# A change to a kernel

A Trainium2 kernel in raw Bass. Each change is traced through the code before it is run; then its result is given, and at the end why.

## The inputs

The reference program's inputs, by name, type and shape:

~~~text
L0_attn_x: float32 [8, 512, 128]
L0_attn_time_maa_x: float32 [1, 1, 128]
L0_attn_time_maa: float32 [4, 1, 1, 128]
L0_attn_time_maa_w1: float32 [128, 128]
L0_attn_time_maa_w2: float32 [4, 128, 32]
L0_attn_time_decay: float32 [1, 1, 128]
L0_attn_time_decay_w1: float32 [64, 128]
L0_attn_time_decay_w2: float32 [128, 64]
L0_attn_time_aaaaa: float32 [1, 1, 128]
L0_attn_time_aaa_w1: float32 [16, 128]
L0_attn_time_aaa_w2: float32 [128, 16]
L0_attn_time_kkk_w1: float32 [16, 128]
L0_attn_time_kkk_w2: float32 [128, 16]
L0_attn_gate_w1: float32 [128, 128]
L0_attn_gate_w2: float32 [128, 128]
L0_attn_time_misc_a: float32 [1, 1, 128]
L0_attn_ma_w1: float32 [16, 128]
L0_attn_ma_w2: float32 [128, 16]
L0_attn_time_misc_k: float32 [1, 1, 128]
L0_attn_mk_w1: float32 [16, 128]
L0_attn_mk_w2: float32 [128, 16]
L0_attn_receptance: float32 [128, 128]
L0_attn_key_w: float32 [128, 128]
L0_attn_value: float32 [128, 128]
L0_attn_output: float32 [128, 128]
L0_attn_ln_w: float32 [128]
L0_attn_ln_b: float32 [128]
L0_attn_time_faaaa: float32 [128]
L0_ffn_Wr: float32 [48, 128]
L0_ffn_W1: float32 [48, 4, 128, 128]
L0_ffn_b1: float32 [48, 4, 128]
L0_ffn_W2: float32 [48, 4, 128, 32]
L0_ffn_b2: float32 [48, 4, 32]
L1_attn_Wq: float32 [256, 128]
L1_attn_Wk: float32 [256, 128]
L1_attn_Wv: float32 [128, 128]
L1_attn_Wo: float32 [128, 128]
L1_ffn_Wg: float32 [128, 8]
L1_ffn_W1: float32 [8, 128, 512]
L1_ffn_b1: float32 [8, 512]
L1_ffn_W2: float32 [8, 512, 128]
L1_ffn_b2: float32 [8, 128]
L2_attn_qkv_w: float32 [128, 384]
L2_attn_qkv_b: float32 [384]
L2_attn_out_w: float32 [128, 128]
L2_attn_out_b: float32 [128]
L2_attn_g_attn: float32 [128]
L2_attn_b_attn: float32 [128]
L2_attn_g1: float32 [128]
L2_attn_b1: float32 [128]
L2_attn_g2: float32 [128]
L2_attn_b2: float32 [128]
L2_attn_w_ctx: float32 [128, 128]
L2_attn_w_x: float32 [128, 128]
L2_attn_b_inl: float32 [128]
L2_attn_ff_w1: float32 [128, 512]
L2_attn_ff_b1: float32 [512]
L2_attn_ff_w2: float32 [512, 128]
L2_attn_ff_b2: float32 [128]
L2_ffn_w1_w: float32 [512, 128]
L2_ffn_w1_s: float32 [512]
L2_ffn_w2_w: float32 [512, 128]
L2_ffn_w2_s: float32 [512]
L2_ffn_h1_w: float32 [512, 512]
L2_ffn_h1_s: float32 [512]
L2_ffn_h2_w: float32 [512, 512]
L2_ffn_h2_s: float32 [512]
L2_ffn_w3_w: float32 [128, 512]
L2_ffn_w3_s: float32 [128]
L3_attn_W_in: float32 [128, 812]
L3_attn_W_out: float32 [256, 128]
L3_attn_dt_bias: float32 [4]
L3_attn_B_bias: float32 [4, 128]
L3_attn_C_bias: float32 [4, 128]
L3_attn_B_norm_w: float32 [128]
L3_attn_C_norm_w: float32 [128]
L3_attn_D: float32 [4]
L3_ffn_Wq: float32 [128, 128]
L3_ffn_Wk: float32 [128, 128]
L3_ffn_Wv: float32 [128, 128]
L3_ffn_Wo: float32 [128, 128]
L3_ffn_Wff: float32 [128, 128]
~~~

## The kernel

This version passes the check below. Parts that the changes do not touch are left out, as marked.

~~~python
from contextlib import ExitStack
import numpy as np
import concourse.bass as bass
from concourse import mybir
F32 = mybir.dt.float32
BF16 = mybir.dt.bfloat16
U32 = mybir.dt.uint32
I32 = mybir.dt.int32
ALU = mybir.AluOpType
ACT = mybir.ActivationFunctionType
AX = mybir.AxisListType
B, T, C = 8, 512, 128
NT = B * T
NB = T // 128
E, CAP, S4 = 48, 128, 4
E1, CAP1, BITS = 8, 1024, 30
LANES = 2
def sems(nc, ctx, tag, names, lanes=1):
    made = {n: [nc.alloc_semaphore(f"{tag}_{n}{a}") for a in range(lanes)] for n in names.split()}
    ctx.callback(clear, nc, [s for lane in made.values() for s in lane])
    return made if lanes > 1 else {n: s[0] for n, s in made.items()}
# ... lines 22 to 24 left out
def norm_phase(nc, K, layer, src="X", dst="XN", gain=None, shift=None):
    X, XN, cst = K[src], K[dst], K["cst"]
    L = 4
    with ExitStack() as ctx:
        S = sems(nc, ctx, f"n{layer}", "mean cent sq var std rstd gained xn", L)
# ... lines 30 to 81 left out
M = T // 2
PAIRQ = 16
KK, PP, BB, KV, RR, VV, BON, GG, YV = 0, 2, 3, 5, 7, 9, 11, 13, 15
CP, USED, EARLY = 32, VV + 2, 96
def landing(tile):
    return tile[:, 0:USED * 8 * CP].rearrange("p (q n m) -> p q n m", n=8, m=CP)
def first_columns(sp, K, rows, sem, quantities=range(USED)):
    Qh = K["Qd"].rearrange("q b (h n) t -> q (b h) n t", n=8)
    for q in quantities:
        sp.dma_start(landing(K["SX"])[rows, q], Qh[q, rows, :, 0:CP]).then_inc(sem, 16)
def rwkv_pre_phase(nc, K):
    XN, cst, W, Qd = K["XN"], K["cst"], K["w0"], K["Qd"]
    with ExitStack() as ctx:
        S = sems(nc, ctx, "rp", "dots mm wide pairw corr pairs bb kv diff xxx mixps mix delta xf lowps low hips hev kksq z "
                 "lateps a ma mk nrm az ez lz w ew wm km f1 f2 k2 kn rn kkn b vps v k3 rk bonps q stored0 stored1", LANES)
        ps = ctx.enter_context(nc.psum_tensor("rp_ps", [128, LANES, 4, T], F32))
        sb = lambda name, n: ctx.enter_context(nc.sbuf_tensor("rp_" + name, [128, LANES, n, T], F32))
# ... lines 99 to 122 left out
        def _(v):
# ... lines 124 to 147 left out
            for i in range(IT):
# ... lines 149 to 201 left out
                for a in range(LANES):
                    v.wait_ge(S["km"][a], i + 1)
                    v.wait_ge(S["k2"][a], i + 1)
                    v.tensor_tensor(whole(q[a], KV), whole(q[a], KV), t[:, a, 1, :],
                                    ALU.mult).then_inc(S["k3"][a], 1)
                    v.wait_ge(S["k3"][a], i + 1)
                    v.scalar_tensor_tensor(out=t[:, a, 0, :], in0=whole(q[a], RR), scalar=W("faaaa"),
                                           in1=whole(q[a], KV), op0=ALU.mult, op1=ALU.mult).then_inc(S["rk"][a], 1)
                for a in range(LANES):
# ... lines 211 to 214 left out
                    v.tensor_tensor(whole(q[a], BON), ps[:, a, 1, :], whole(q[a], VV),
# ... lines 216 to 218 left out
        def _(g):
            for i in range(IT):
                t, ew, q = buffers(i)
                for a in range(LANES):
                    carried = q[a][:, KK + 1:RR + 1:RR - KK - 1, :]
                    w0, w1 = ew[:, a, 0, 0:M], ew[:, a, 0, M:T]
# ... lines 225 to 231 left out
                    g.tensor_tensor(split(t[:, a, 4, :]), twice(q[a][:, KV]), carried, ALU.mult).then_inc(S["mm"][a], 1)
                    g.wait_ge(S["ew"][a], i + 1)
                    g.tensor_tensor(split(t[:, a, 1, :]), twice(w0), carried, ALU.mult).then_inc(S["wide"][a], 1)
                    g.tensor_tensor(q[a][:, PP], w0, w1, ALU.mult)
                    g.wait_ge(S["mm"][a], i + 1)
                    g.wait_ge(S["rk"][a], i + 1)
                    g.tensor_tensor(q[a][:, BB], q[a][:, BB], w1, ALU.mult)
                    g.tensor_tensor(q[a][:, KV], q[a][:, KV], w1, ALU.mult).then_inc(S["pairw"][a], 1)
                for a in range(LANES):
# ... lines 241 to 245 left out
                    g.tensor_tensor(q[a][:, RR, 0:M - 1], t[:, a, 1, M + 1:T], t[:, a, 2, M + 1:T], ALU.add)
                    g.tensor_tensor(q[a][:, KV], q[a][:, KV], t[:, a, 3, 0:M], ALU.add).then_inc(S["pairs"][a], 1)
        @block.tensor
        def _(pe):
# ... lines 250 to 258 left out
            for i in range(IT):
# ... lines 260 to 268 left out
                for a in range(LANES):
                    pe.wait_ge(S["mix"][a], i + 1)
                    pe.wait_ge(S["corr"][a], i)
                    for f in range(4):
                        r = slice(32 * f, 32 * f + 32)
# ... lines 274 to 309 left out
        def _(act):
            for i in range(IT):
# ... lines 312 to 316 left out
                for a in range(LANES):
                    act.wait_ge(S["lowps"][a], i + 1)
                    act.wait_ge(S[f"stored{i % 2}"][a], 16 * (i // 2))
                    act.activation(whole(q[a], RR), ps[:, a, 0, :], ACT.Copy)
                    act.activation(t[:, a, 0, :], ps[:, a, 1, :], ACT.Tanh)
                    act.activation(t[0:32, a, 1, :], ps[0:32, a, 2, :], ACT.Tanh)
                    act.activation(t[32:64, a, 1, :], ps[32:64, a, 2, :], ACT.Copy)
                    act.activation(t[0:64, a, 2, :], ps[0:64, a, 3, :], ACT.Tanh)
                    act.activation(t[64:128, a, 2, :], ps[64:128, a, 3, :], ACT.Copy).then_inc(S["low"][a], 1)
                for a in range(LANES):
                    act.wait_ge(S["hips"][a], i + 1)
                    act.activation(whole(q[a], GG), ps[:, a, 0, :], ACT.Copy)
                    act.activation(whole(q[a], KV), ps[:, a, 1, :], ACT.Copy).then_inc(S["kv"][a], 1)
# ... lines 330 to 339 left out
                for a in range(LANES):
                    act.wait_ge(S["az"][a], i + 1)
                    act.activation(t[:, a, 0, :], t[:, a, 0, :], ACT.Exp, scale=-1.0).then_inc(S["ez"][a], 1)
# ... lines 343 to 347 left out
                for a in range(LANES):
                    act.wait_ge(S["nrm"][a], i + 1)
                    act.activation(xf[:, a, 1, :], xf[:, a, 1, :], ACT.Exp, scale=-0.5).then_inc(S["rn"][a], 1)
                for a in range(LANES):
# ... lines 352 to 358 left out
                    act.activation(whole(q[a], VV), ps[:, a, 0, :], ACT.Copy).then_inc(S["v"][a], 1)
        @block.sync
        def _(sp):
            for i in range(IT):
                t, ew, q = buffers(i)
                if i == IT - 1:
                    for n in range(2):
                        for a in range(LANES):
                            sp.wait_ge(S[f"stored{n}"][a], 16 * (IT // 2 - n))
                    first_columns(sp, K, slice(0, EARLY), early)
                    sp.wait_ge(early, 16 * USED)
                for a in range(LANES):
# ... lines 371 to 373 left out
                    sp.dma_start(Qd[:, i * LANES + a].rearrange("q c t -> c q t"), q[a]).then_inc(S[f"stored{i % 2}"][a], 16)
            for a in range(LANES):
                for n in range(2):
                    sp.wait_ge(S[f"stored{n}"][a], 16 * (IT // 2))
def scan_and_experts_phase(nc, K):
    cst, Xt, Acc, IDX, WGT, best, at = K["cst"], K["Xt"], K["Acc"], K["IDX"], K["WGT"], K["BEST"], K["AT"]
    w1d, w2d, b1d, b2d = K["A"]["e_w1"], K["A"]["e_w2"], K["A"]["e_b1"], K["A"]["e_b2"]
    Qd, Yd = K["Qd"], K["Yd"]
    N, V4 = 8, 4
    R = 64 + E
    Qh = Qd.rearrange("q b (h n) t -> q (b h) n t", n=N)
# ... lines 385 to 402 stand in the diff
        yo = yops[:, 0:2 * HP * N]
        y = ctx.enter_context(nc.sbuf_tensor("rs_y", [128, LANES, N, 2, CP], F32))
        atf = ctx.enter_context(nc.sbuf_tensor("ch_atf", [R, CAP], F32))
        t = ctx.enter_context(nc.sbuf_tensor("ch_t", [128, 2, R], F32))
        val = ctx.enter_context(nc.sbuf_tensor("ch_val", [128, E], F32))
        first = ctx.enter_context(nc.sbuf_tensor("ch_first", [128, E], F32))
        second = ctx.enter_context(nc.sbuf_tensor("ch_second", [128, E], F32))
        diff = ctx.enter_context(nc.sbuf_tensor("ch_diff", [128, E], F32))
        w = ctx.enter_context(nc.sbuf_tensor("ch_w", [E, CAP], F32))
        small = ctx.enter_context(nc.sbuf_tensor("ch_small", [E, 3], F32))
        X = sems(nc, ctx, "ex", "w fetched tps xgt hps h yps y added", EL)
        biases = sems(nc, ctx, "exb", "biases")["biases"]
        tps = ctx.enter_context(nc.psum_tensor("ex_tps", [128, T], F32))
        hps = ctx.enter_context(nc.psum_tensor("ex_hps", [128, 2, S4, CAP], F32))
        yps = ctx.enter_context(nc.psum_tensor("ex_yps", [128, 512], F32))
        w1 = ctx.enter_context(nc.sbuf_tensor("ex_w1", [128, EL, S4, 128], F32))
# ... lines 419 to 444 stand in the diff
            sp.dma_start(b1[:], b1d).then_inc(biases, 16)
            for s in range(LOTS // 2):
                a = s % LANES
                if s:
                    sp.wait_ge(S["laid"][a], s // LANES * 2)
                    for q in range(USED):
                        sp.dma_start(land[a][:, q], Qh[q, :, :, s * CP:(s + 1) * CP]).then_inc(S["loaded"][a], 16)
                for n in (2 * s, 2 * s + 1):
                    for e in group(n):
                        of = n * EG + e % EG
                        sp.wait_ge(X["yps"][e], n // TURN)
                        sp.dma_start(w1[:, e], w1d[of].rearrange("s d m -> d s m")).then_inc(X["w"][e], 16)
                        sp.dma_start(w2[:, e], w2d[of].rearrange("s m k -> m s k")).then_inc(X["w"][e], 16)
                        sp.dma_start(b2[:, e], b2d[0:1, of * C:(of + 1) * C]).then_inc(X["w"][e], 16)
        @block.gpsimd
        def _(g):
# ... lines 461 to 469 stand in the diff
                e, of = group(n)[k], n * EG + k
                g.wait_ge(X["y"][e], n // TURN + 1)
                if e:
                    g.wait_ge(X["added"][e - 1], 16 * (n // TURN + 1))
                else:
# ... lines 475 to 519 stand in the diff
            pe.wait_ge(P["side"], 1)
            for n in range(2):
                last = pe.matmul(flips[:, n, :], cst("flip"), t[:, n, part(1)], start=True, stop=True)
            last.then_inc(P["flipped"], 1)
            pe.wait_ge(P["val"], 1)
            pe.transpose(rowsps, val[:], cst("ident")).then_inc(P["rows"], 1)
            pe.wait_ge(P["w"], 1)
# ... lines 527 to 543 stand in the diff
                    pe.wait_ge(X["y"][(e - 1) % EL], i + (e >= 1))
                    out = yps[:, 0:C]
                    pe.matmul(out, cst("ones")[0:1, :], b2[0:1, e, :], start=True, stop=False,
                              skip_group_check=True)
                    for s in range(S4):
# ... lines 549 to 558 stand in the diff
            v.memset(st[:, 1, 7], 0.0).then_inc(Y["zeroed"], 1)
            v.wait_ge(P["turned"], 1)
            v.tensor_copy(t[:], turnedps).then_inc(P["side"], 1)
            v.wait_ge(P["flipped"], 1)
            v.tensor_tensor(first[:], t[:, 0, part(0)], flips[:, 0, :], ALU.is_ge).then_inc(P["first"], 1)
            v.tensor_tensor(val[:], t[:, 0, part(0)], flips[:, 0, :], ALU.max).then_inc(P["val"], 1)
            v.tensor_scalar(second[:], flips[:, 1, :], float(NT // 2), None, ALU.add).then_inc(P["at2"], 1)
            v.wait_ge(P["at2"], 1)
            v.tensor_tensor(diff[:], t[:, 1, part(0)], second[:], ALU.subtract).then_inc(P["diff"], 1)
            v.wait_ge(P["first"], 1)
            v.wait_ge(P["diff"], 1)
            v.tensor_tensor(diff[:], diff[:], first[:], ALU.mult).then_inc(P["gated"], 1)
            v.wait_ge(P["gated"], 1)
            v.tensor_tensor(IDX[:], second[:], diff[:], ALU.add).then_inc(P["idx"], 1)
            v.wait_ge(P["rows"], 1)
            v.tensor_reduce(small[:, 0:1], rowsps, AX.X, ALU.max, negate=True).then_inc(P["neg"], 1)
            v.wait_ge(P["e"], 1)
            v.reciprocal(small[:, 2:3], small[:, 1:2]).then_inc(P["rsum"], 1)
            v.wait_ge(P["rsum"], 1)
            v.tensor_scalar(w[:], w[:], small[:, 2:3], None, ALU.mult).then_inc(P["w"], 1)
# ... lines 579 to 585 stand in the diff
                return n % CP * 8 + names.index(name) * 2 + half + 1
            def done(name, n, half):
# ... lines 588 to 594 stand in the diff
                here = lay[:, n // CP % LANES, n % CP, q:q + many, :]
                return here.unsqueeze(2).to_broadcast([128, many, V4, N])
            for n in range(PAIRS):
# ... lines 598 to 611 stand in the diff
                    if half and n and n % HP == 0:
# ... lines 613 to 634 stand in the diff
                a = n // 2 % LANES
                act.wait_ge(S["loaded"][a], 16 * USED * (n // 4 + 1))
                if n >= 4:
                    act.wait_ge(Y["out"], 2 * (n - 3))
                rows = slice(n % 2 * HP, n % 2 * HP + HP)
                act.activation(columns(n).rearrange("p m q n -> p (q n) m"), land[a][:, :, :, rows].rearrange("p q n m -> p (q n) m"),
                               ACT.Copy).then_inc(S["laid"][a], 1)
            def copy_out(n, part):
                act.wait_ge(S["full"][part], n + 1)
                if n >= 2:
                    act.wait_ge(Y["out"], 2 * (n - 1))
                act.activation(hist[:, n % 2, part * 8:part * 8 + 8].rearrange("p m v k -> p (m v k)"),
                               st[:, part].rearrange("p m v k -> p (m v k)"), ACT.Copy).then_inc(Y["hist"], 1)
            def keep(n):
                a, i = n // 2 % LANES, n // 4
                act.wait_ge(Y["yo"], n + 1)
                if n % 2 == 0:
                    act.wait_ge(S["stored"][a], 16 * i)
                for e in range(2):
                    last = act.activation(y[:, a, :, e, n % 2 * HP:n % 2 * HP + HP].rearrange("p v m -> p m v"),
                                          yo[:, e * HP * N:(e + 1) * HP * N].rearrange("p (m v) -> p m v", v=N), ACT.Copy)
                last.then_inc(Y["yev"], 1)
                if n % 2:
                    act.wait_ge(Y["yev"], n + 1)
                    act.dma_start(Yd[:, :, :, n // 2 * CP:(n // 2 + 1) * CP], y[:, a]).then_inc(S["stored"][a], 16)
            def experts_in(n):
# ... lines 661 to 668 stand in the diff
                    for s in range(S4):
                        at = (n * EG + e % EG) * S4 + s
                        last = act.activation(h[:, e % EG, s, :], hps[:, e % 2, s, :], ACT.Gelu, bias=b1[:, at:at + 1])
                    last.then_inc(X["h"][e], 1)
            def experts_out(n):
                i = n // TURN
# ... lines 675 to 682 stand in the diff
            lay_out(0)
            lay_out(1)
            act.wait_ge(biases, 16)
            act.wait_ge(P["wgt"], 1)
            experts_in(0)
            experts_out(0)
            for n in range(LOTS):
                if n:
# ... lines 691 to 706 stand in the diff
    X, SX, GX, XN, cst, W = K["X"], K["SX"], K["GX"], K["XN"], K["cst"], K["w0"]
    Qd, Acc = K["Qd"], K["Acc"]
    Yv = K["Yd"].rearrange("(b h) v e m -> b (h v) e m", b=B)
    Av = Acc.rearrange("(b j p) c -> b p j c", p=128, j=NB)
    HALF, VB = B // 2, 3
    with ExitStack() as ctx:
        S = sems(nc, ctx, "rc", "whole mean cent sq var ln rstd scaled shifted o ops gps g prod x")
        loaded = sems(nc, ctx, "rcl", "y", B)["y"]
        rows = sems(nc, ctx, "rca", "acc", B)["acc"]
        fetched = sems(nc, ctx, "rcw", "weights")["weights"]
        mps = ctx.enter_context(nc.psum_tensor("rc_mps", [128, 2, T], F32))
        vps = ctx.enter_context(nc.psum_tensor("rc_vps", [128, VB, T], F32))
        gps = ctx.enter_context(nc.psum_tensor("rc_gps", [128, 2, T], F32))
        ops = ctx.enter_context(nc.psum_tensor("rc_ops", [128, T], F32))
        y = ctx.enter_context(nc.sbuf_tensor("rc_y", [128, B, 3, T], F32))
        yv = ctx.enter_context(nc.sbuf_tensor("rc_yv", [128, B, M], F32))
        acc = ctx.enter_context(nc.sbuf_tensor("rc_acc", [128, B, NB, C], F32))
        root = ctx.enter_context(nc.sbuf_tensor("rc_root", [128, B, T], F32))
        block = ctx.enter_context(nc.Block())
        def batch(b):
            return slice(b * T, (b + 1) * T)
        def place(n):
            return root[:, n, :] if n < B else GX[:, batch(n - B)]
        def turned(tile):
            return tile.rearrange("p (m e) -> p e m", e=2)
        @block.sync
        def _(sp):
            def rwkv(b):
                sp.dma_start(y[:, b, 0, 1:M], Yv[b, :, 0, 0:M - 1]).then_inc(loaded[b], 16)
                sp.dma_start(y[:, b, 0, M:T], Yv[b, :, 1]).then_inc(loaded[b], 16)
                sp.dma_start(yv[:, b, :], Qd[YV, b]).then_inc(loaded[b], 16)
                sp.dma_start(y[:, b, 1:3, :].rearrange("p q (e m) -> p (q e) m", e=2),
                             Qd[BON:BON + 4, b].rearrange("q c t -> c q t")).then_inc(loaded[b], 16)
            for b in range(HALF):
                rwkv(b)
            for b in range(B):
                sp.dma_start(acc[:, b], Av[b]).then_inc(rows[b], 16)
# ... lines 744 to 749 left out
        def _(pe):
# ... lines 751 to 767 left out
            def rows_turned(b):
                pe.wait_ge(rows[b], 16)
                if b >= 2:
                    pe.wait_ge(S["g"], b - 1)
                for j in range(NB):
                    last = pe.transpose(gps[:, b % 2, j * 128:(j + 1) * 128], acc[:, b, j, :], cst("ident"))
                last.then_inc(S["gps"], 1)
            def output(b):
                pe.wait_ge(S["o"], b + 1)
                if b:
                    pe.wait_ge(S["prod"], b)
                pe.matmul(ops[:], W("output"), y[:, b, 0, :], start=True, stop=True).then_inc(S["ops"], 1)
# ... lines 780 to 790 left out
            output(0)
            mean(5)
            output(1)
# ... lines 794 to 797 left out
            output(2)
# ... lines 799 to 802 left out
            output(3)
# ... lines 804 to 811 left out
            output(4)
            output(5)
# ... lines 814 to 816 left out
            output(6)
            variance(B + 2)
            mean(B + 5)
            output(7)
# ... lines 821 to 828 left out
        def _(act):
# ... lines 830 to 836 left out
            def inverse(n):
                act.wait_ge(S["ln"], n + 1)
                act.activation(place(n), place(n), ACT.Exp, scale=-0.5).then_inc(S["rstd"], 1)
# ... lines 840 to 876 left out
        def _(v):
            def whole(b):
                v.wait_ge(loaded[b], 64)
# ... lines 880 to 901 left out
            def added(b):
# ... lines 903 to 956 left out
def open_phase(nc, K, parts, loads):
    X, XN, GX, cst, W, Xt, Acc, LOG = K["X"], K["XN"], K["GX"], K["cst"], K["w0"], K["Xt"], K["Acc"], K["LOG"]
    IT = B // 2
    Xv = Xt.rearrange("(b j p) c -> b p j c", p=128, j=NB)
    with ExitStack() as ctx:
        S = sems(nc, ctx, "op", "mean cent sq var ln rstd xn logps logit tps tok zero blank")
        D = sems(nc, ctx, "opd", "first weights zeroed")
        x_in = sems(nc, ctx, "opx", "x", B)["x"]
        stored = sems(nc, ctx, "ops", "stored", 2)["stored"]
# ... lines 966 to 968 left out
        tps = ctx.enter_context(nc.psum_tensor("op_tps", [128, 2, NB, C], F32))
# ... lines 970 to 1083 left out
def close_phase(nc, K, tag, Acc=None, w=None, loads=()):
    X, SX, GX, XN, cst = K["X"], K["SX"], K["GX"], K["XN"], K["cst"]
    VB = 4
    with ExitStack() as ctx:
        S = sems(nc, ctx, tag, "gps g pps prod x mean cent sq var ln rstd xn")
        loaded = sems(nc, ctx, tag + "l", "acc", B)["acc"] if Acc is not None else None
# ... lines 1090 to 1094 left out
        acc = ctx.enter_context(nc.sbuf_tensor(tag + "_acc", [128, B, NB, C], F32)) if Acc is not None else None
# ... lines 1096 to 1183 left out
def split_and_choose_phase(nc, K):
    XN, VA, Pd, SX, cst, W = K["XN"], K["VA"], K["Pd"], K["SX"], K["cst"], K["w1"]
    Sd, Xt, Acc, HI, LO = K["Sd"], K["Xt1"], K["Acc1"], K["HI"], K["LO"]
    H, D, N = 16, 8, 4
    PER = 128 // E1
    ROUNDS, EARLY = BITS + 1, 2
    Xv = Xt.rearrange("(b h j p) c -> b h p j c", p=128, j=2, h=2)
    with ExitStack() as ctx:
        P = sems(nc, ctx, "czp", "out back thr0 cand count total keep thr lists need eqn off rank ok sel last off2 pos turned int parts zero zeroed")
        S = sems(nc, ctx, "s1", "score ps hi r mid lo vps v vt sum tps tok")
        logps = sems(nc, ctx, "s1l", "ps", 2)["ps"]
        stored = sems(nc, ctx, "s1s", "stored", 2 * N)["stored"]
# ... lines 1196 to 1199 left out
        tps = ctx.enter_context(nc.psum_tensor("s1_tps", [128, 2, C + E1], F32))
        tail = ctx.enter_context(nc.psum_tensor("s1_tail", [128, T], F32))
        tot, turned = tail[:, 0:1], tail[:, 256:512].rearrange("p (h x) -> p h x", h=2)
        r = ctx.enter_context(nc.sbuf_tensor("s1_r", [128, N, T], F32))
        p = ctx.enter_context(nc.sbuf_tensor("s1_p", [128, 2, N, 3, T], BF16))
        rows = ctx.enter_context(nc.sbuf_tensor("cz_rows", [E1, NT], F32))
        sc = ctx.enter_context(nc.sbuf_tensor("cz_sc", [128, NT // PER], F32))
# ... lines 1207 to 1210 left out
        keep = ctx.enter_context(nc.sbuf_tensor("cz_keep", [128, 1], U32))
# ... lines 1212 to 1356 left out
        def _(v):
# ... lines 1358 to 1363 left out
            def sums(b):
                v.wait_ge(S["vt"], b + 1)
                v.tensor_tensor_scan(SX[:, batch(b)], cst("onerow")[:, 0:T], vt[:], 0.0, ALU.mult, ALU.add).then_inc(S["sum"], 1)
# ... lines 1367 to 1391 left out
                    v.tensor_scalar(keep[:], tot, float(CAP1), None, ALU.is_ge).then_inc(P["keep"], 1)
# ... lines 1393 to 1412 left out
            v.tensor_copy(cnt[:], m[:, 1, NT // PER - 1:NT // PER]).then_inc(P["last"], 1)
# ... lines 1414 to 1425 left out
def inertia_phase(nc, K):
    XN, SX, cst, W = K["XN"], K["SX"], K["cst"], K["w2"]
    ITERS, F = 8, 4
    SETS = ((0, 1, 2), (3, 4, 5), (6, 7))
    P, WIDE = len(SETS), 3
# ... lines 1431 to 1437 left out
    with ExitStack() as ctx:
        S = sems(nc, ctx, "in", "proj sx x2 x3 mean cent sq var ln rstd scaled n step_x pre u vel xs tmp up h down out")
        ps = ctx.enter_context(nc.psum_tensor("in_ps", [128, WIDE, T], F32))
        nps = ctx.enter_context(nc.psum_tensor("in_nps", [128, 2, T], F32))
        hps = ctx.enter_context(nc.psum_tensor("in_hps", [128, 3, T], F32))
        sb = lambda name, n: ctx.enter_context(nc.sbuf_tensor("in_" + name, [128, n, T], F32))
        x2, xs, rs = sb("x2", B), sb("xs", B), sb("rs", 2 * WIDE)
# ... lines 1445 to 1460 left out
        def _(pe):
# ... lines 1462 to 1488 left out
            def step(p, k):
# ... lines 1490 to 1543 left out
        def _(act):
# ... lines 1545 to 1565 left out
            def step(p, k):
# ... lines 1567 to 1607 left out
        def _(v):
# ... lines 1609 to 1625 left out
            def step(p, k):
# ... lines 1627 to 1669 left out
def run_of(Pd, row, side, n, heads):
    first = 3 - n if side else 0
    return Pd[row, side, first:first + n].rearrange("c (d h) t -> (c d) h t", h=16)[:, heads]
def norm_and_split_phase(nc, K, tag, w, gated=False, gain=None, shift=None, bias=None, qscale=1.0, stacks=None, loads=()):
    X, SX, GX, cst, VA, Pd, wv = K["X"], K["SX"], K["GX"], K["cst"], K["VA"], K["Pd"], w("v")
    src, dst = (X, K["XN"]) if gated else (K["XN"], SX)
    H, D, N, PB = 16, 8, 2, 4
    with ExitStack() as ctx:
        S = sems(nc, ctx, tag, "g prod x mean cent sq var ln rstd gained xn ps hi r mid lo vps v ones blank stacked")
        stored = sems(nc, ctx, tag + "s", "stored", PB * N)["stored"]
# ... lines 1680 to 1806 left out
                    v.tensor_tensor(SX[:, batch(b)], SX[:, batch(b)], GX[:, batch(b)], ALU.mult).then_inc(S["prod"], 1)
# ... lines 1808 to 1860 left out
GROUPS, GH = 4, 4
def open_bank(pe, K, bank):
    pe.matmul(bank, K["zero"][:, 0:128], K["zero"][:], start=True, stop=False, skip_group_check=True)
def causal_phase(nc, K):
    VA, Pd, out = K["VA"], K["Pd"], K["SX"]
    H, D, DV = GROUPS * GH, 8, 8
    BUF = 2 * GH
    SLOTS, ALL = B * H, B * GROUPS
    SHIFT = TERMS * D
    LOADS = 16 * (2 * len(RUNS) + 1)
    keep = K["cb_f32"]("keep")
    with ExitStack() as ctx:
        S = sems(nc, ctx, "at", "ready score power kept3 kept1 va av out rec y")
# ... lines 1874 to 1949 left out
        def _(act):
            for s in range(SLOTS):
# ... lines 1952 to 1954 left out
                act.activation(pw[:, s % BUF, 0:SPAN], ps[:, s % 2, 0:SPAN], ACT.Exp,
                               scale=float(1 / np.sqrt(D))).then_inc(S["power"], 1)
        @block.gpsimd
        def _(gp):
            def fetch(G):
                g, i = G % GROUPS, G // GROUPS
                if G >= GROUPS:
                    gp.wait_ge(S["av"], G - GROUPS + 1)
                gp.tensor_copy(va[:, :, g * GH:(g + 1) * GH, :, 0],
                               VA[:, i * NB:(i + 1) * NB, g * GH:(g + 1) * GH, 0:DV]).then_inc(S["va"], 1)
# ... lines 1965 to 2007 left out
def attention_and_experts_phase(nc, K):
    VA, Pd, cst, W, out = K["VA"], K["Pd"], K["cst"], K["w1"], K["SX"]
    Xt, Acc, HI, LO = K["Xt1"], K["Acc1"], K["HI"], K["LO"]
    H, D, DV = GROUPS * GH, 16, 8
    BUF, SB = 2 * GH, 3
    SLOTS, ALL = B * H, B * GROUPS
    LOADS = 16 * 2 * len(RUNS)
    F, NC, CH, XB = 4, CAP1 // 128, 32, 3
    NU, STEPS, FIRST, WB = 2 * E1, 15, 4, 4
    UPS, IN, DOWN, BACK, LIST = (0, 1, 2, 3), 4, 5, 6, 14
    with ExitStack() as ctx:
        S = sems(nc, ctx, "ta", "ready rows score power kept3 kept1 va av out eps num rec y")
# ... lines 2020 to 2023 left out
        X = sems(nc, ctx, "f1x", "fetched added", NU)
        loaded = sems(nc, ctx, "f1w", "w", E1)["w"]
# ... lines 2026 to 2030 left out
        d, xgt = K["XN"][:, 4 * T:5 * T], K["XN"][:, 5 * T:6 * T]
# ... lines 2032 to 2034 left out
        rows = ctx.enter_context(nc.sbuf_tensor("ta_rows", [2, 128 + T], BF16))
# ... lines 2036 to 2040 left out
        tall = ctx.enter_context(nc.sbuf_tensor("f1_tall", [128, 2, 16, 128], BF16))
        hot = ctx.enter_context(nc.sbuf_tensor("f1_hot", [128, CH, NC], F32))
        wide = ctx.enter_context(nc.sbuf_tensor("f1_wide", [128, CH, 2, NC], BF16))
        first = ctx.enter_context(nc.sbuf_tensor("f1_first", [128, NC], F32))
        idx = ctx.enter_context(nc.sbuf_tensor("f1_idx", [128, E1, NC], U32))
        xg = ctx.enter_context(nc.sbuf_tensor("f1_xg", [128, XB, 4, C + E1], F32))
# ... lines 2047 to 2087 left out
        def _(pe):
# ... lines 2089 to 2147 left out
            def experts(s):
                e, step = step_at(s)
# ... lines 2150 to 2194 left out
        def _(act):
            def fetch(G):
                if G >= GROUPS:
                    act.wait_ge(S["av"], G - GROUPS + 1)
                g, i = G % GROUPS, G // GROUPS
                act.activation(va[:, :, g * GH:(g + 1) * GH, :, 0], VA[:, i * NB:(i + 1) * NB, g * GH:(g + 1) * GH, 0:DV],
                               ACT.Copy).then_inc(S["va"], 1)
# ... lines 2202 to 2207 left out
            def experts(s):
                e, step = step_at(s)
# ... lines 2210 to 2230 left out
        def _(g):
            def fetch(u):
                g.wait_ge(L["idx"], u // 2 + 1)
                if u >= XB:
                    g.wait_ge(U["y"], u - XB + 1)
                for c in range(4):
                    at = 4 * (u % 2) + c
                    g.indirect_dma_start(xg[:, u % XB, c, :], None, Xt,
                                         bass.IndirectOffsetOnAxis(ap=idx[:, u // 2, at:at + 1], axis=0)
                                         ).then_inc(X["fetched"][u], 16)
# ... lines 2241 to 2263 left out
        def _(v):
# ... lines 2265 to 2289 left out
                v.tensor_scalar(first[:], fps[:, 0:NC], 128.0, None, ALU.mult).then_inc(L["first"], 1)
                v.wait_ge(L["first"], e + 1)
                v.tensor_tensor(idx[:, e, :], first[:], fps[:, NC:2 * NC], ALU.add).then_inc(L["idx"], 1)
            def columns(u):
                v.wait_ge(U["in_ps"], u + 1)
                if u:
                    v.wait_ge(U["up_ps"], ups(u))
                v.tensor_copy(xgt, fps[:]).then_inc(U["xgt"], 1)
# ... lines 2298 to 2304 left out
            def experts(s):
                e, step = step_at(s)
# ... lines 2307 to 2338 left out
            def finish(i, part):
                sums = out[:, i * T:(i + 1) * T]
# ... lines 2341 to 2374 left out
def maxima_and_mlp_phase(nc, K):
    XN, GX, W = K["XN"], K["GX"], K["w2f"]
    F = 4
    STEPS = F + 4 * F + 2
    Pd, Md, cst = K["Pd"], K["Md"], K["cst"]
    H, D = GROUPS * GH, 8
    R = TERMS * D
    LOADS = 16 * 2 * len(RUNS)
    with ExitStack() as ctx:
        S = sems(nc, ctx, "mx", "tps hi mid stored")
        G = sems(nc, ctx, "mxg", "loaded", GROUPS)["loaded"]
        U = sems(nc, ctx, "mxu", "far top", 3)
        M = sems(nc, ctx, "gm", "ops out")
        N = sems(nc, ctx, "mxn", "blank next")
        L = [sems(nc, ctx, f"gm{n}", "ps sb", F) for n in range(4)]
        ps = ctx.enter_context(nc.psum_tensor("mx_ps", [128, 3, T], F32))
        sums = ctx.enter_context(nc.sbuf_tensor("mx_sums", [128, 3, T], F32))
# ... lines 2392 to 2395 left out
        tps = ctx.enter_context(nc.psum_tensor("mx_tps", [H, T], F32))
# ... lines 2397 to 2500 left out
        def _(act):
            with act.Fori(0, B) as i:
                for f in range(F):
                    act.wait_ge(L[0]["ps"][f], i + 1)
                    act.wait_ge(L[3]["ps"][F - 1], i)
                    act.activation(h1[:, f, :], mps[:, 2 * f % F, :], ACT.Silu,
                                   scale=W("s1")[:, f:f + 1]).then_inc(L[0]["sb"][f], 1)
                for n, dst, sc in ((2, h1, "sh1"), (3, h2, "sh2")):
                    for f in range(F):
# ... lines 2510 to 2512 left out
                        act.activation(dst[:, f, :], mps[:, f, :], ACT.Gelu,
                                       scale=W(sc)[:, f:f + 1]).then_inc(L[n]["sb"][f], 1)
# ... lines 2515 to 2517 left out
def column_attention_phase(nc, K):
    GX, VA, Pd = K["GX"], K["VA"], K["Pd"]
    qs, ks = K["qs"], K["ks"]
    H, D = GROUPS * GH, 8
    M = 32
    AHEAD, BANKS = 5, 6
    BUF = 8
    HEADS, ALL = B * H, B * GROUPS
    LOADS = 16 * 2 * len(RUNS)
    with ExitStack() as ctx:
        S = sems(nc, ctx, "ca", "score top exp recip vs vs0 value out")
        loaded = sems(nc, ctx, "cal", "loaded", 2)["loaded"]
# ... lines 2530 to 2638 left out
def l2_gelu_and_rows_phase(nc, K, loads):
    GX, SX, XN, cst, W, W3, Rd, COL = K["GX"], K["SX"], K["XN"], K["cst"], K["w3"], K["w3r"], K["Rd"], K["COL"]
    HB = B * 4
    with ExitStack() as ctx:
        S = sems(nc, ctx, "lg", "z copied sq ss ln rs n")
# ... lines 2644 to 2770 left out
def ssm_phase(nc, K, out_to):
    XN, SX, cst, W, Rd, COL = K["XN"], K["SX"], K["cst"], K["w3a"], K["Rd"], K["COL"]
    X, GX = K["X"], K["GX"]
# ... lines 2774 to 2777 left out
    with ExitStack() as ctx:
        S = sems(nc, ctx, "ss", "dx bcps ang pj2 xt sq ms std rs norm at th n n1 c1 c2 clamp "
                 "sin abs cos cosm turn yz sps s gx sum stored z0 z0sb z1 z1sb")
# ... lines 2781 to 2783 left out
        sb = lambda name, *n: ctx.enter_context(nc.sbuf_tensor("ss_" + name, [128, *n], F32))
# ... lines 2785 to 2827 left out
            def turned(i):
                pe.wait_ge(S["std"], i + 1)
                project(i, 0, W("in_turned")[:, 0:128])
                project(i, 1, W("in_turned")[:, 128:256]).then_inc(S["turn"], 1)
# ... lines 2832 to 2981 left out
            def turned(i, h):
                g.wait_ge(HD["t2"][h], i + 1)
                if h >= 2:
                    g.wait_ge(HD["qk"][h - 2], i + 1)
                else:
                    g.wait_ge(HD["qk"][h + 2], i)
                for n in range(2):
                    last = g.tensor_tensor(kq[:, h % 2, K_ if n == 0 else Q_, :], t2[:, h % 2, n, :], t3[:, h % 2, n, :],
                                           ALU.add)
                last.then_inc(HD["turned"][h], 1)
# ... lines 2992 to 3190 left out
    def turned(a):
        return np.concatenate([a[..., 32:64], a[..., 0:32], np.zeros_like(a[..., 64:])], -1)
# ... lines 3193 to 3205 left out
    rows = np.zeros((C, B, 3, B, 4), np.float32)
# ... lines 3207 to 3223 left out
    half = 0.5 * np.arange(1, T + 1)
    rows = np.broadcast_to(np.arange(128) % 4 == 1, (2, 128))
# ... lines 3226 to 3256 left out
        full = np.zeros((128, a.shape[1]), np.float32)
# ... lines 3258 to 3264 left out
        at, rows, n = place[name]
# ... lines 3266 to 3274 left out
        K = {"A": A}
# ... lines 3276 to 3284 left out
        def tile(scope, name, shape, dtype, layer=""):
# ... lines 3286 to 3292 left out
        second = weights(middle, "w1")
# ... lines 3294 to 3300 left out
            tile(layer, "WGT", [128, E], F32)
# ... lines 3302 to 3380 left out
~~~

## The check

Each version is built for the chip and then run in the instruction-level simulator with its race detector on. The run must end, and the outputs must be finite and agree with the reference within bounds. A version can fail by a data race, a semaphore race, a deadlock, NaN or inf, wrong values, a read of memory that it has not written, or a refusal by the build. The simulator fills memory that was never written with NaN and refuses most reads of bytes that still belong to an earlier tile. The race detector takes semaphore waits and drains, with what follows from them, as order. Queue order serves between TensorE's matmuls and transposes, except in the row-tile case below; on another engine it does not order a compute instruction's write after an earlier compute instruction's read, whatever the distance. It also counts as data races, when nothing orders them, two engines on one PSUM bank and 32-partition quadrant, reads included; two matmuls from different row tiles of one tiling mode into one bank and quadrant; and two Pool instructions in which different Q7 cores both read or both write the same 16 partitions, the cores being counted from each operand's start partition. A wait on an engine's compute instruction covers its earlier compute instructions. Most reads of SBUF or PSUM bytes last written under another tensor's name are refused, padding included.

## Change 1, to the kernel above

~~~diff
--- before.py
+++ after.py
@@ -385,18 +385,21 @@
     HP = CP // 2
     LOTS = M // HP
     EL, EG = 12, 3
+    RING = 2 * EG
     TURN = EL // EG
     part = lambda a: slice(64 * a, 64 * a + E)
     with ExitStack() as ctx:
-        S = sems(nc, ctx, "rs", "loaded laid stored full first second used", 2)
-        Y = sems(nc, ctx, "ry", "hist out yo yev zeroed")
+        S = sems(nc, ctx, "rs", "loaded laid stored full first second vk used", 2)
+        Y = sems(nc, ctx, "ry", "hist out late yo yev zeroed")
         P = sems(nc, ctx, "ch", "atf turned side flipped at2 val first diff gated rows neg e rsum w cols idx wgt")
         chain = sems(nc, ctx, "rsc", "chain", LOTS // 2)["chain"]
         land = [landing(K[n]) for n in ("SX", "GX")]
         lay = ctx.enter_context(nc.sbuf_tensor("rs_lay", [128, LANES, CP, USED, N], F32))
         st = ctx.enter_context(nc.psum_tensor("rs_st", [128, 2, 8, N, N], F32))
         sa = ctx.enter_context(nc.psum_tensor("rs_sa", [128, 512], F32))[:, 0:2 * N].rearrange("p (h s v) -> p h s v", h=2, s=2)
-        run = ctx.enter_context(nc.sbuf_tensor("rs_run", [128, 2, 2 * HP + 5, N, N], F32))
+        run = ctx.enter_context(nc.sbuf_tensor("rs_run", [128, 2, 2 * HP + 2, N, N, 2], F32))
+        FREE = USED * N * CP
+        vk = K["SX"][:, FREE:FREE + HP * N * N].rearrange("p (m v k) -> p m v k", v=N, k=N)
         hist = K["XN"][:, 0:2 * HP * N * N].rearrange("p (l m v k) -> p l m v k", l=2, v=N, k=N)
         prod = K["XN"][:, 2 * HP * N * N:4 * HP * N * N].rearrange("p (k e m v) -> p k e m v", k=N, e=2, v=N)
         yops = ctx.enter_context(nc.psum_tensor("rs_yo", [128, 512], F32))
@@ -419,26 +422,32 @@
         w2 = ctx.enter_context(nc.sbuf_tensor("ex_w2", [128, EL, S4, 32], F32))
         b1 = ctx.enter_context(nc.sbuf_tensor("ex_b1", [128, E * S4], F32))
         b2 = ctx.enter_context(nc.sbuf_tensor("ex_b2", [1, EL, C], F32))
-        xg = ctx.enter_context(nc.sbuf_tensor("ex_xg", [CAP, EL, C], F32))
-        xgt = ctx.enter_context(nc.sbuf_tensor("ex_xgt", [128, EL, CAP], F32))
+        xg = ctx.enter_context(nc.sbuf_tensor("ex_xg", [CAP, RING, C], F32))
+        xgt = ctx.enter_context(nc.sbuf_tensor("ex_xgt", [128, RING, CAP], F32))
         h = ctx.enter_context(nc.sbuf_tensor("ex_h", [128, EG, S4, CAP], F32))
-        ye = ctx.enter_context(nc.sbuf_tensor("ex_y", [CAP, EL, C], F32))
+        ye = K["GX"][:, FREE:FREE + RING * C].rearrange("p (e c) -> p e c", c=C)
         turnedps = tps[:, 0:2 * R].rearrange("p (n r) -> p n r", n=2)
         flips = yps[:, 0:2 * E].rearrange("p (n e) -> p n e", n=2)
         rowsps, colsps = hps[0:E, 0, 0, :], hps[:, 0, 1, 0:E]
         block = ctx.enter_context(nc.Block())
         def group(n):
             return range(n % TURN * EG, n % TURN * EG + EG)
+        def ring(e, i):
+            return (e - RING) % EL, i + (e >= RING)
         def columns(n):
             return lay[:, n // 2 % LANES, n % 2 * HP:n % 2 * HP + HP]
         def tall(n, q):
             return columns(n)[:, :, q, :].unsqueeze(3).to_broadcast([128, HP, N, N])
         def broad(n, q):
             return columns(n)[:, :, q, :].unsqueeze(2).to_broadcast([128, HP, N, N])
-        def slot(n, q):
-            return run[:, n % 2, 5 + q:5 + q + 2 * HP - 1:2]
-        def turned(n, e):
-            return prod[:, :, e].rearrange("p k m v -> p m v k")
+        def given_sums(n):
+            return run[:, n % 2, 2:2 * HP + 1:2, :, :, 1]
+        def turned(e, rows):
+            return prod[:, :, e, rows].rearrange("p k m v -> p m v k")
+        def by_r(n, e, rows):
+            here = columns(n)[:, rows, RR + e, :]
+            return here.unsqueeze(2).to_broadcast([128, here.shape[1], N, N])
+        ALL, LOW, HIGH = slice(0, HP), slice(0, 8), slice(8, HP)
         @block.sync
         def _(sp):
             first_columns(sp, K, slice(EARLY, 128), S["loaded"][0], range(0, USED, 2))
@@ -461,9 +470,10 @@
             def fetch(n):
                 for e in group(n):
                     of = n * EG + e % EG
-                    g.wait_ge(X["tps"][e], n // TURN)
+                    old, times = ring(e, n // TURN)
+                    g.wait_ge(X["tps"][old], times)
                     g.nop(nofuse=True)
-                    g.indirect_dma_start(xg[:, e, :], None, Xt,
+                    g.indirect_dma_start(xg[:, e % RING, :], None, Xt,
                                          bass.IndirectOffsetOnAxis(ap=IDX[:, of:of + 1], axis=0)
                                          ).then_inc(X["fetched"][e], 16)
             def add(n, k):
@@ -475,45 +485,60 @@
                     g.wait_ge(X["added"][EL - 1], 16 * (n // TURN))
                 g.nop(nofuse=True)
                 g.indirect_dma_start(Acc, bass.IndirectOffsetOnAxis(ap=IDX[:, of:of + 1], axis=0),
-                                     ye[:, e, :], None, compute_op=ALU.add).then_inc(X["added"][e], 16)
+                                     ye[:, e % RING, :], None, compute_op=ALU.add).then_inc(X["added"][e], 16)
             def first_product(n):
                 g.wait_ge(S["laid"][n // 2 % LANES], n // 4 * 2 + n % 2 + 1)
                 g.wait_ge(S["used"][n % 2], n // 2)
-                g.tensor_tensor(slot(n, 0), tall(n, VV), broad(n, KV), ALU.mult).then_inc(S["first"][n % 2], 1)
+                g.tensor_tensor(given_sums(n), tall(n, VV), broad(n, KV), ALU.mult).then_inc(S["first"][n % 2], 1)
             def second_product(n):
                 g.wait_ge(S["laid"][n // 2 % LANES], n // 4 * 2 + n % 2 + 1)
-                g.tensor_tensor(slot(n, 1), tall(n, VV + 1), broad(n, KV + 1), ALU.mult).then_inc(S["second"][n % 2], 1)
-            def output(n, e):
-                g.wait_ge(Y["hist"], 2 * (n + 1))
+                g.wait_ge(S["vk"][0], (n + 1) // 2)
+                g.wait_ge(S["vk"][1], n // 2)
+                g.tensor_tensor(vk, tall(n, VV + 1), broad(n, KV + 1), ALU.mult).then_inc(S["second"][n % 2], 1)
+            def both_products(n):
+                g.wait_ge(S["first"][n % 2], n // 2 + 1)
+                g.wait_ge(S["second"][n % 2], n // 2 + 1)
+                g.tensor_tensor(given_sums(n), given_sums(n), vk, ALU.add).then_inc(S["vk"][n % 2], 1)
+            def output(n, e, rows=ALL):
+                g.wait_ge(Y["hist"], 2 * n + (1 if rows == LOW else 2))
                 g.wait_ge(Y["yo"], n)
-                g.tensor_tensor(turned(n, e), hist[:, n % 2], broad(n, RR + e), ALU.mult).then_inc(Y["out"], 1)
+                g.tensor_tensor(turned(e, rows), hist[:, n % 2, rows], by_r(n, e, rows), ALU.mult).then_inc(Y["out"], 1)
             g.wait_ge(P["idx"], 1)
             fetch(0)
             second_product(0)
-            for n in range(LOTS):
-                if n + 1 < LOTS:
-                    fetch(n + 1)
-                    first_product(n + 1)
+            for n in range(LOTS - 1):
+                fetch(n + 1)
+                first_product(n + 1)
                 add(n, 0)
-                if n + 1 < LOTS:
-                    second_product(n + 1)
+                second_product(n + 1)
+                both_products(n + 1)
                 add(n, 1)
                 if n:
                     output(n - 1, 0)
                 add(n, 2)
                 if n:
                     output(n - 1, 1)
-            output(LOTS - 1, 0)
+            output(LOTS - 2, 0)
+            output(LOTS - 2, 1)
+            add(LOTS - 1, 0)
+            output(LOTS - 1, 0, LOW)
+            output(LOTS - 1, 1, LOW)
+            add(LOTS - 1, 1)
+            output(LOTS - 1, 0, HIGH)
+            add(LOTS - 1, 2)
             g.wait_ge(X["added"][EL - 1], 16 * (LOTS // TURN))
         @block.tensor
         def _(pe):
-            def sums(n):
-                pe.wait_ge(Y["out"], 2 * (n + 1))
+            def sums(n, rows=ALL):
+                pe.wait_ge(Y["out"], 2 * (n + 1) + (rows == HIGH))
+                if rows == HIGH:
+                    pe.wait_ge(Y["late"], 1)
                 pe.wait_ge(Y["yev"], n)
                 for k in range(N):
-                    last = pe.matmul(yo, cst("ident"), prod[:, k].rearrange("p e m v -> p (e m v)"),
+                    last = pe.matmul(yo.rearrange("p (e m v) -> p e m v", e=2, v=N)[:, :, rows], cst("ident"), prod[:, k, :, rows],
                                      start=(k == 0), stop=(k == N - 1))
-                last.then_inc(Y["yo"], 1)
+                if rows != LOW:
+                    last.then_inc(Y["yo"], 1)
             pe.wait_ge(P["atf"], 1)
             pe.transpose(turnedps[:, 0, :], best[:], cst("ident")[0:R, 0:R])
             pe.transpose(turnedps[:, 1, :], atf[:], cst("ident")[0:R, 0:R]).then_inc(P["turned"], 1)
@@ -527,17 +552,19 @@
             pe.transpose(colsps, w[:], cst("ident")[0:E, 0:E]).then_inc(P["cols"], 1)
             pe.wait_ge(P["wgt"], 1)
             for n in range(LOTS):
+                if n >= 2:
+                    sums(n - 2)
                 i = n // TURN
                 for e in group(n):
                     one, two = (e - 1) % EL, (e - 2) % EL
                     pe.wait_ge(X["fetched"][e], 16 * (i + 1))
                     pe.wait_ge(X["xgt"][one], i + (e >= 1))
-                    pe.transpose(tps[:, 0:CAP], xg[:, e, :], cst("ident")).then_inc(X["tps"][e], 1)
+                    pe.transpose(tps[:, 0:CAP], xg[:, e % RING, :], cst("ident")).then_inc(X["tps"][e], 1)
                     pe.wait_ge(X["xgt"][e], i + 1)
                     pe.wait_ge(X["w"][e], 48 * (i + 1))
                     pe.wait_ge(X["h"][two], i + (e >= 2))
                     for s in range(S4):
-                        last = pe.matmul(hps[:, e % 2, s, :], w1[:, e, s, :], xgt[:, e, :], start=True, stop=True)
+                        last = pe.matmul(hps[:, e % 2, s, :], w1[:, e, s, :], xgt[:, e % RING, :], start=True, stop=True)
                     last.then_inc(X["hps"][e], 1)
                 for e in group(n):
                     pe.wait_ge(X["h"][e], i + 1)
@@ -549,10 +576,9 @@
                         last = pe.matmul(out[:, 32 * s:32 * s + 32], h[:, e % EG, s, :], w2[:, e, s, :],
                                          start=False, stop=(s == S4 - 1), skip_group_check=True)
                     last.then_inc(X["yps"][e], 1)
-                if n >= 2:
-                    sums(n - 2)
             sums(LOTS - 2)
-            sums(LOTS - 1)
+            sums(LOTS - 1, LOW)
+            sums(LOTS - 1, HIGH)
         @block.vector
         def _(v):
             v.tensor_copy(atf[:], at[:]).then_inc(P["atf"], 1)
@@ -579,7 +605,10 @@
             v.wait_ge(P["cols"], 1)
             v.tensor_copy(WGT[:], colsps).then_inc(P["wgt"], 1)
             v.wait_ge(S["laid"][0], 1)
-            v.tensor_tensor(slot(0, 0), tall(0, VV), broad(0, KV), ALU.mult).then_inc(S["first"][0], 1)
+            v.tensor_tensor(given_sums(0), tall(0, VV), broad(0, KV), ALU.mult).then_inc(S["first"][0], 1)
+            v.wait_ge(S["first"][0], 1)
+            v.wait_ge(S["second"][0], 1)
+            v.tensor_tensor(given_sums(0), given_sums(0), vk, ALU.add).then_inc(S["vk"][0], 1)
             PAIRS = LOTS * HP
             names = ("kkd", "sa", "outer", "sum")
             def count(name, n, half):
@@ -588,7 +617,7 @@
                 v.wait_ge(chain[n // CP], count(name, n, half))
             def state(n, half):
                 return st[:, n // 8 % 2, n % 8, half * V4:half * V4 + V4]
-            def slots(n, q, many, half):
+            def rows(n, q, many, half):
                 at = n % HP * 2 + q
                 return run[:, n // HP % 2, at:at + many, half * V4:half * V4 + V4]
             def given(n, q, many):
@@ -598,14 +627,13 @@
                 lot, step = n // HP, chain[n // CP]
                 if n % HP == 0:
                     v.wait_ge(S["laid"][lot // 2 % LANES], lot // 4 * 2 + lot % 2 + 1)
-                    v.wait_ge(S["first"][lot % 2], lot // 2 + 1)
-                    v.wait_ge(S["second"][lot % 2], lot // 2 + 1)
+                    v.wait_ge(S["vk"][lot % 2], lot // 2 + 1)
                 for half in range(2):
                     if n:
                         done("sum", n - 1, half)
                     else:
                         v.wait_ge(Y["zeroed"], 1)
-                    v.tensor_tensor(slots(n, 0, 3, half), state(n - 1, half).unsqueeze(1).to_broadcast([128, 3, V4, N]),
+                    v.tensor_tensor(rows(n, 0, 3, half)[:, :, :, :, 0], state(n - 1, half).unsqueeze(1).to_broadcast([128, 3, V4, N]),
                                     given(n, KK, 3), ALU.mult).then_inc(step, 1)
                 for half in range(2):
                     done("kkd", n, half)
@@ -613,22 +641,22 @@
                         v.nop().then_inc(S["used"][1 - lot % 2], 1)
                     if half and n and n % 8 == 0:
                         v.nop().then_inc(S["full"][1 - n // 8 % 2], 1)
-                    v.tensor_reduce(sa[:, half], slots(n, 0, 2, half), AX.X, ALU.add).then_inc(step, 1)
+                    v.tensor_reduce(sa[:, half], rows(n, 0, 2, half)[:, :, :, :, 0], AX.X, ALU.add).then_inc(step, 1)
                 for half in range(2):
                     done("sa", n, half)
-                    v.tensor_tensor(slots(n, 3, 2, half), sa[:, half].unsqueeze(3).to_broadcast([128, 2, V4, N]),
+                    v.tensor_tensor(rows(n, 3, 1, half)[:, 0].rearrange("p v k s -> p s v k"), sa[:, half].unsqueeze(3).to_broadcast([128, 2, V4, N]),
                                     given(n, BB, 2), ALU.mult).then_inc(step, 1)
                 for half in range(2):
                     done("outer", n, half)
                     if n % 8 == 0 and n >= 16 and not half:
                         v.wait_ge(Y["hist"], n // 8 - 1)
-                    v.tensor_reduce(state(n, half), slots(n, 2, 5, half).rearrange("p s v k -> p v k s"), AX.X,
-                                    ALU.add).then_inc(step, 1)
+                    v.tensor_reduce(state(n, half).rearrange("p v k -> p (v k)"),
+                                    rows(n, 2, 2, half).rearrange("p r v k s -> p (v k) r s"), AX.XY, ALU.add).then_inc(step, 1)
             done("sum", PAIRS - 1, 1)
             v.nop().then_inc(S["full"][1], 1)
             v.wait_ge(Y["hist"], 2 * LOTS)
             v.wait_ge(Y["yo"], LOTS - 1)
-            v.tensor_tensor(turned(LOTS - 1, 1), hist[:, (LOTS - 1) % 2], broad(LOTS - 1, RR + 1), ALU.mult).then_inc(Y["out"], 1)
+            v.tensor_tensor(turned(1, HIGH), hist[:, (LOTS - 1) % 2, HIGH], by_r(LOTS - 1, 1, HIGH), ALU.mult).then_inc(Y["late"], 1)
         @block.scalar
         def _(act):
             def lay_out(n):
@@ -661,8 +689,9 @@
                 i = n // TURN
                 for e in group(n):
                     act.wait_ge(X["tps"][e], i + 1)
-                    act.wait_ge(X["hps"][e], i)
-                    act.activation(xgt[:, e, :], tps[:, 0:CAP], ACT.Copy).then_inc(X["xgt"][e], 1)
+                    old, times = ring(e, i)
+                    act.wait_ge(X["hps"][old], times)
+                    act.activation(xgt[:, e % RING, :], tps[:, 0:CAP], ACT.Copy).then_inc(X["xgt"][e], 1)
                 for e in group(n):
                     act.wait_ge(X["hps"][e], i + 1)
                     act.wait_ge(X["yps"][(e - EG) % EL], i + (e >= EG))
@@ -675,8 +704,9 @@
                 for e in group(n):
                     of = n * EG + e % EG
                     act.wait_ge(X["yps"][e], i + 1)
-                    act.wait_ge(X["added"][e], 16 * i)
-                    act.activation(ye[:, e, :], yps[:, 0:C], ACT.Copy, scale=WGT[:, of:of + 1]).then_inc(X["y"][e], 1)
+                    old, times = ring(e, i)
+                    act.wait_ge(X["added"][old], 16 * times)
+                    act.activation(ye[:, e % RING, :], yps[:, 0:C], ACT.Copy, scale=WGT[:, of:of + 1]).then_inc(X["y"][e], 1)
             first_columns(act, K, slice(EARLY, 128), S["loaded"][0], range(1, USED, 2))
             act.wait_ge(P["neg"], 1)
             act.activation(w[:], rowsps, ACT.Exp, bias=small[:, 0:1], accum_out=small[:, 1:2]).then_inc(P["e"], 1)
@@ -691,16 +721,16 @@
                     copy_out(n - 1, 1)
                 if n + 2 < LOTS:
                     lay_out(n + 2)
-                if n >= 3:
-                    keep(n - 3)
                 if n + 1 < LOTS:
                     experts_in(n + 1)
                 copy_out(n, 0)
+                if n >= 2:
+                    keep(n - 2)
                 if n + 1 < LOTS:
                     experts_out(n + 1)
             copy_out(LOTS - 1, 1)
-            for n in range(LOTS - 3, LOTS):
-                keep(n)
+            keep(LOTS - 2)
+            keep(LOTS - 1)
             for a in range(LANES):
                 act.wait_ge(S["stored"][a], 16 * (LOTS // 4))
 def rwkv_close_phase(nc, K, loads):
~~~

### Trace

1. The hunks in order, with constants M=256, CP=32, HP=16, LOTS=16, N=8, EL=12, EG=3, TURN=4, USED=11.
 - Setup: RING=6. New semaphores `vk` (2 lanes) and `late`. `run` becomes [128,2,34,8,8,2]. `vk` is carved from SX at column 2816.
 - Buffers: `xg` and `xgt` shrink to 6 slots, and `ye` moves into GX at 2816. New helpers are `ring`, `given_sums`, `turned(e, rows)` and `by_r`.
 - Pool fetch/add: slots become e % RING, with the old-user wait given by `ring`.
 - Pool products: the second product goes to `vk` and `both_products` adds in place. The last lot's output is split LOW/HIGH.
 - TensorE: `sums` takes rows, and the call `sums(n - 2)` moves from the end of the loop body to its start.
 - VectorE: lot 0's add is new. The state sum is now a reduction over XY of two rows. The last product increments `late`.
 - ScalarE: ring waits are added. `keep(n - 3)` before `experts_in(n + 1)` becomes `keep(n - 2)` after `copy_out(n, 0)`. The tail keeps 14 and 15.

2. Space and aliasing. `run` goes from 2·37·64·4 = 18944 to 2·34·128·4 = 34816 bytes, +15872. `xg` and `xgt` give back 3072 each and `ye` 6144, so the net is +3584. The whole total cannot be formed from the printed lines. `vk` ends at 2816+1024=3840 and `ye` at 2816+768=3584, both inside the 4096 columns (B·T). The landings end at 2816, so neither overlaps them.

3. Is the new `run` layout right? At local step m, kkd writes rows 2m..2m+2 at s=0. The reduction for `sa` reads rows 2m and 2m+1 at s=0. Outer writes row 2m+3 at s=0,1. The sum reads rows 2m+2 and 2m+3 at both s: state·PP, the given sum, and the two outers. `given_sums` is `2:2 * HP + 1:2`, rows 2,4..32, 16 of them, so m's is row 2m+2. At m=15 the last row is 33, inside 34. The view "p (v k) r s" is [128,32,2,2] because v stride 16 is 8·2. It is reduced to [128,32], matching the 32-element state half. This closes.

4. Are `vk` and its counts ordered? `second_product(n)` waits vk[0] ≥ (n+1)//2 and vk[1] ≥ n//2. At n=1 that is 1 and 0 (lot 0's VectorE add), at n=2 it is 1 and 1, at n=15 it is 8 and 7: all earlier adds. `both_products(n)` waits for both products, including the Pool's own, so Pool order is not relied on. VectorE waits vk[lot%2] ≥ lot//2+1. The Pool's increment of first[0] for lot 2 is behind used[0] ≥ 1, and second[0]'s is behind vk[0] ≥ 1, so lot 0's waits meet one increment each. It closes.

5. Rings. For e=6, i=0 `ring` gives (0, 1). The fetch of slot 0 waits tps[0] ≥ 1, `xgt` waits hps[0] ≥ 1 and `ye` waits added[0] ≥ 16. For e=0, i=1 it gives (6, 1). Each is the previous holder of the slot. Closes.

6. Last lot. `out` reaches 30 after lot 14. LOW adds two (32) and HIGH one (33). `sums(15, LOW)` waits 32, and HIGH waits 33 and late ≥ 1. LOW waits hist ≥ 31, which is `copy_out(15, 0)`, rows 0..7. HIGH's start matmul clears written bits over the bank, not data, as the Trainium skill's PSUM page states, and LOW's group has already stopped. LOW's values stay. The counts close.

7. Could the two moved calls wait on each other? The TensorE body for n now begins:
 `if n >= 2: sums(n - 2)`
 and only afterwards has `pe.transpose(tps[:, 0:CAP], xg[:, e % RING, :], ...).then_inc(X["tps"][e], 1)`. Inside sums(m) stands `pe.wait_ge(Y["yev"], n)`, so sums(m) needs yev ≥ m, i.e. keeps 0..m-1. `keep` increments `Y["yev"]` once, on its last activation.
 The ScalarE body for n is: copy_out(n-1,1), lay_out(n+2), experts_in(n+1), copy_out(n,0), keep(n-2), experts_out(n+1). `experts_in` begins with `act.wait_ge(X["tps"][e], i + 1)`.

8. First trips by hand.
 - ScalarE n=0: experts_in(1) needs tps[3..5], from TensorE n=1, which has no sums. It passes.
 - ScalarE n=1: experts_in(2) needs tps[6..8], from TensorE n=2. That starts with sums(0): out ≥ 2 and yev ≥ 0. Outputs of lot 0 are issued in Pool trip 1. They need hist ≥ 2, given by copy_out(0,1) at the start of ScalarE trip 1, and adds of lot 1, whose y came from experts_out(1) in trip 0. It passes.
 - ScalarE n=2: experts_in(3), group 9..11, i=0, waits tps[9] ≥ 1. The only increment of tps[9] to 1 is TensorE trip 3's transpose.
 - TensorE n=3: it begins with sums(1), which waits out ≥ 4 and then yev ≥ 1. The first yev increment is keep(0).
 - keep(0) is in ScalarE trip 2, after experts_in(3).

9. Can anything break the circle? Is there another `yev` increment, or an earlier keep? The tail issues only keep(14) and keep(15), and the loop's first keep is at n=2, behind experts_in(3). ScalarE is in order, so keep(0) cannot pass the blocked wait, and TensorE's transpose stands behind its own wait. The old placement had sums(n-2) after the transposes and expert matmuls of n, so experts_in(3) could finish without yev. The circle stays: ScalarE waits tps[9], TensorE waits yev.

10. Weighing. The ring slots, `run` layout, `vk` ordering and last-lot counts hold as printed, and the SBUF growth is small though its total is not shown. The cycle needs no timing: it is met on every schedule at ScalarE trip 2 and TensorE trip 3, before any output of this phase is complete. The forecast is a deadlock.

Verdict before the run: it deadlocks (chance of passing: 3 in 100).

### Result

The version deadlocked.

~~~text
DeadlockException: Deadlock detected!
simulate(): machine quiescent with 49 timeline(s) still parked — deadlock:
  core 0 I-2031: parked on SemWait { wait: SyncWait { sync_type: semaphore, id: 228, ant_name: Some("ex_yps9"), wait_mode: sem_ge_imm, wait_value: Some(1), wait_reg: None }, receive_overhead_ns: 0 }
  core 0 I-2369: parked on SemWait { wait: SyncWait { sync_type: semaphore, id: 240, ant_name: Some("ex_y9"), wait_mode: sem_ge_imm, wait_value: Some(1), wait_reg: None }, receive_overhead_ns: 8 }
  core 0 I-3149: parked on SemWait { wait: SyncWait { sync_type: semaphore, id: 120, ant_name: Some("ry_yev0"), wait_mode: sem_ge_imm, wait_value: Some(1), wait_reg: None }, receive_overhead_ns: 29 }
  core 0 I-4804: parked on SemWait { wait: SyncWait { sync_type: semaphore, id: 116, ant_name: Some("ry_hist0"), wait_mode: sem_ge_imm, wait_value: Some(5), wait_reg: None }, receive_overhead_ns: 7 }
[cut]
~~~

## Trying a fix

Steps 8 and 9 found it. Line I-3149, `ry_yev0` at 1, is TensorE in `sums(1)`. I-2031 (`ex_yps9`), I-2369 (`ex_y9`) and I-4804 (`ry_hist0` at 5) are the starved SyncE, Pool and VectorE. ScalarE's `tps[9]` wait is likely in the cut part.

~~~diff
--- before.py
+++ after.py
@@ -553,6 +553,4 @@
             pe.wait_ge(P["wgt"], 1)
             for n in range(LOTS):
-                if n >= 2:
-                    sums(n - 2)
                 i = n // TURN
                 for e in group(n):
@@ -577,4 +575,6 @@
                                          start=False, stop=(s == S4 - 1), skip_group_check=True)
                     last.then_inc(X["yps"][e], 1)
+                if n >= 2:
+                    sums(n - 2)
             sums(LOTS - 2)
             sums(LOTS - 1, LOW)
~~~

Transposes of lot 3 now follow only `sums(0)`, which needs no `yev`, so `experts_in(3)` ends and `keep(0)` can run. In general `sums(n - 2)` needs `keep(n - 3)`, in ScalarE trip n-1, whose expert inputs TensorE has already supplied. The tail still gives `yo` 14, 15 and 16 in order. No count or space changes. The risk is a race or wrong value in the ring, `vk` or split output, which the deadlock hid. Chance of passing: 86 in 100.

The patched version passed the check.

The run confirms that the wait cycle is gone and that no race or wrong value stood behind it in the simulator; the patched version was not run on a chip. One sentence above is off: the loop's last trip gives `yo` 14, in `sums(13)`, and the tail gives only 15 and 16; the order holds. The patch cures the fault. It gives up the TensorE half of the reordering: `sums(n - 2)` again follows the expert matmuls, while `keep(n - 2)` stays moved. By the code's waits, the call could also stand between the two expert loops of the trip; no run tested that.

## Why change 1 failed

The rule that decides is the code's waits plus in-order issue: an engine blocked on a wait issues nothing that stands behind it. The Trainium skill's TensorE page gives ScalarE a strict FIFO and keeps matmuls in program order, so a chip would hang too (not run).

Before the change, each trip's `sums(n - 2)` stood behind that trip's transposes. TensorE had thus raised every `tps` count that `experts_in` awaited before it asked for `yev`.

The trace in hindsight. The forecast was right, and steps 7 to 9 decided it. Recounted and holding: the net growth of 3584 bytes, the 16 given rows ending at row 32, the `vk` waits of 8 and 7 for lot 15, and the `out` counts 32 and 33. Step 2's space total rests on left-out lines. The build went through, and the pass of the patched version settles space, the `run` layout, the rings and the last-lot split for the simulator only. The trace named no second fault, and the run showed none.

To carry over. When a wait-bearing call moves ahead of work that another in-order engine needs, walk both queues trip by trip from the first use, and check that the increment it awaits does not stand behind a wait that only the work now behind the call can meet. Here the move of `sums(n - 2)` alone closes the circle: with `keep(n - 3)` left in its old place, `keep(0)` stands in ScalarE trip 3, still behind `experts_in(3)`.
